# A change to a kernel

A Trainium2 kernel in raw Bass. Each change is traced through the code before it is run; then its result is given, and at the end why.

## The inputs

From the reference program:

~~~python
kernel_name = 'mk_adaln_d1_jaxref_r4_82917f'
_drawn_inputs = setup_inputs
def setup_inputs(seed: int=0):
    np.random.seed(seed)
    _w = jnp.asarray
    def _L0_attn_setup():
        import jax, jax.numpy as jnp
        import numpy as np
        B, S, DIN, DIM = (1, 1024, 256, 256)
        NH, NKV = (16, 4)
        HD = DIM // NH
        GS = NH // NKV
        key = jax.random.key(seed)
        ks = jax.random.split(key, 5)
        def w(k, shape, fan_in):
            return jax.random.normal(k, shape, jnp.float32) * fan_in ** (-0.5)
        return {'x': jax.random.normal(ks[0], (B, S, DIN), jnp.float32), 'wq': w(ks[1], (DIM, DIN), DIN), 'wk': w(ks[2], (NKV * HD, DIN), DIN), 'wv': w(ks[3], (NKV * HD, DIN), DIN), 'wo': w(ks[4], (DIM, DIM), DIM)}
    _L0_attn_in = _L0_attn_setup()
    def _L0_ffn_setup():
        import jax, jax.numpy as jnp
        import numpy as np
        HIDDEN = 256
        INTER = 1024
        key = jax.random.key(seed)
        k1, k2, k3, k4, k5 = jax.random.split(key, 5)
        hidden_states = jax.random.normal(k1, (4, 512, HIDDEN), dtype=jnp.float32)
        W1 = jax.random.normal(k2, (HIDDEN, INTER), dtype=jnp.float32) * (1.0 / np.sqrt(HIDDEN))
        b1 = jax.random.normal(k3, (INTER,), dtype=jnp.float32) * 0.02
        W2 = jax.random.normal(k4, (INTER, HIDDEN), dtype=jnp.float32) * (1.0 / np.sqrt(INTER))
        b2 = jax.random.normal(k5, (HIDDEN,), dtype=jnp.float32) * 0.02
        return {'hidden_states': hidden_states, 'W1': W1, 'b1': b1, 'W2': W2, 'b2': b2}
    _L0_ffn_in = _L0_ffn_setup()
    _L0_c = _w((lambda *s: np.random.randn(*s).astype(np.float32) * 0.05)(2, 256))
    _L0_wmod = _w((lambda *s: np.random.randn(*s).astype(np.float32) * 0.05)(256, 6 * 256) * 256 ** (-0.5))
    _d = {'L0_attn_x': _L0_attn_in['x'], 'L0_attn_wq': _L0_attn_in['wq'], 'L0_attn_wk': _L0_attn_in['wk'], 'L0_attn_wv': _L0_attn_in['wv'], 'L0_attn_wo': _L0_attn_in['wo'], 'L0_ffn_W1': _L0_ffn_in['W1'], 'L0_ffn_b1': _L0_ffn_in['b1'], 'L0_ffn_W2': _L0_ffn_in['W2'], 'L0_ffn_b2': _L0_ffn_in['b2'], 'L0_c': _L0_c, 'L0_wmod': _L0_wmod}
    _x0 = _d['L0_attn_x']
    _d['L0_attn_x'] = jax.random.normal(jax.random.fold_in(jax.random.key(seed), 1), (2, 2048, 256), dtype=_x0.dtype)
    del _x0
    return _d
def setup_inputs(seed=0):
    import zlib
    import numpy as np
    out = dict(_drawn_inputs(seed))
    spreads = {}
    factors = {'L0_ffn_b1': 8.0, 'L0_ffn_b2': 8.0}
    for name, (base, spread) in spreads.items():
        noise = np.random.default_rng([zlib.crc32(name.encode()), seed]).standard_normal(out[name].shape)
        drawn = base * np.exp(spread * noise) if base else spread * noise
        out[name] = jnp.asarray(drawn.astype(out[name].dtype))
    for name, factor in factors.items():
        out[name] = (out[name] * factor).astype(out[name].dtype)
    return out
~~~

## The kernel

This version passes the check below. Parts that the changes do not touch are left out, as marked.

~~~python
from contextlib import ExitStack
import numpy as np
import concourse.bass as bass
from concourse import mybir
F32 = mybir.dt.float32
F32R = mybir.dt.float32r
BF16 = mybir.dt.bfloat16
ACT = mybir.ActivationFunctionType
ALU = mybir.AluOpType
AX_X = mybir.AxisListType.X
B, S, D = 2, 2048, 256
HEADS, GROUPS, HD = 16, 4, 16
GH = HEADS // GROUPS
INTER = 1024
EPS = 1e-5
SCALE = float(HD) ** -0.5
P = 128
CHUNK = 512
CT = CHUNK // P
CHUNKS = S // CHUNK
TILES = S // P
DH = D // P
MT = INTER // P
HALF_HEADS = HEADS // DH
Q_PARTS = (0, 0, 0, 1, 1, 2)
K_PARTS = (0, 1, 2, 0, 1, 0)
ROWS = len(Q_PARTS) * HD
SHIFT_ROWS = ROWS + 2
VW = 32
RING = 3
BEGUN = 1
DMA = 16
NEG = -3.0e38
BANKS = 8
MISC = 7
SCORE_BANKS = (0, 1, 2)
MAX_BANKS = (3, 4, 5)
OUT_BANK = 6
SPLIT = ("q", "kv", "up")
PIECES = {"q": DH, "kv": DH, "wo": 2, "up": DH, "down": MT}
LEAD = 2.8
SCALES = 6
PROBS = 3
VALUES = 1.9
XN = 1
def columns(c, j):
    return CHUNK - max(0, j - CT * c) * P
def te_time(step):
    if step[0] == "scores":
        return columns(step[1], step[3])
    if step[0] == "values":
        return 4 * columns(step[1], step[3])
    if step[0] == "fill":
        return (3 if step[1] in SPLIT else 4) * CHUNK if step[1] in PIECES else 2 * CHUNK
    return 0
def ve_time(step):
    _, c, _, _, i, k = step
    return CHUNK + 64 if k < c else (i + 1) * P + 64
WINDOW = 16
HOP = 150
ROW_DMA = 2300
class Model:
    def __init__(self):
        self.pe = self.act = self.dve = self.pool = 0.0
        self.done = {}
        self.exps, self.frees, self.scored = [], [], {}
        self.bank = 0.0
    def get(self, *key):
        return self.done.get(key, float("inf"))
    def ready(self, step):
        kind = step[0]
# ... lines 72 to 102 left out
        if kind in ("xn1", "xn2"):
# ... lines 104 to 108 left out
        _, what, c, n, piece = step
        when = [self.bank + HOP if piece == 0 else 0]
        if what in ("xT", "hT"):
# ... lines 112 to 127 left out
    def on_act(self, width, ready):
        self.act = max(self.act, ready + HOP) + 52 + 0.83 * width
        return self.act
    def on_dve(self, width, ready):
        self.dve = max(self.dve, ready + HOP) + 65 + 1.04 * width
        return self.dve
    def take(self, step):
        kind, ready = step[0], self.ready(step)
# ... lines 136 to 163 left out
        elif kind in ("ln1", "ln2"):
# ... lines 165 to 167 left out
        elif kind in ("xn1", "xn2"):
# ... lines 169 to 207 left out
    for place, step in enumerate(plan):
# ... lines 209 to 213 left out
        _, _, q = min((max(model.ready(q[-1][1]), model.pe), q[-1][0], n) for n, q in enumerate(queues)
                      if q and q[-1][0] <= first + WINDOW)
# ... lines 216 to 218 left out
def make_plan():
    def fill(what, c, count):
        return [("fill", what, c, n, p) for n in range(count) for p in range(PIECES.get(what, 1))]
    def maxima(c, g):
        return [("max", c, g, m, i, k) for m in range(GH) for i in range(CT) for k in range(c + 1)]
    def project(c):
        steps = fill("kv", c, 1) + fill("q", c, 1) + [("middle", "kv", c, 0)]
        return steps + fill("q", c, DH)[DH:] + [("middle", "q", c, 0)] + fill("v", c, 1) + [("middle", "q", c, 1)]
    def stats(kind, c):
        return [(kind, c, i) for i in range(CT)]
# ... lines 229 to 233 left out
    def spread(steps, begin, end):
        for n, step in enumerate(steps):
            placed.append((begin + (n + 0.5) * (end - begin) / len(steps), len(placed), step))
# ... lines 237 to 293 left out
        middle.insert(spot, ("scale", n))
    middle = [("load", CHUNKS - 1), ("load_back",), ("shifts", 1)] + fit(middle)
    end = CHUNKS - 1
    maxima_0 = maxima(0, 0)
    loads = [("load", c) for c in range(CHUNKS - 1)]
    rows = [("negmax", 0, 0), ("maxrows", 0, 0)]
    intro = loads + stats("ln1", 0) + fill("mod", 0, 1) + [("shifts", 0)] + stats("xn1", 0) + fill("xT", 0, DH)
    intro += [("split", "qkv")] + project(0) + fill("gate", 0, B) + [("split", "up")] + maxima_0 + rows
    turn = {}
    for ahead_too in (True, False):
        def ahead(steps):
            return steps if ahead_too else []
        up, down = fill("up", end, MT), fill("down", end, CT // 2)
        steps = ahead(loads + stats("ln1", 0) + [("shifts", 0)]) + [("fill", "oT", *rounds[-1], 0)]
# ... lines 308 to 316 left out
def ends(step):
    return step[0] == "fill" and step[4] == PIECES.get(step[1], 1) - 1
class Tally:
    def __init__(self, sections, count, base=0, chosen=None):
        self.base, self.upto, total = base, [], []
        for sec, steps in enumerate(sections):
            upto, sum_ = {}, 0
            for step in steps:
                sum_ += count(step) if count else step in chosen[sec]
                upto[step] = sum_
            self.upto.append(upto)
            total.append(sum_)
        self.intro, self.body = total[0], total[1]
    def value(self, sec, b, k):
        if sec == INTRO:
            return self.base + k
        return b * self.body + (self.intro + self.base + k)
    def before(self, sec, b):
        return self.value(sec, b, 0)
    def at(self, sec, b, step, plus=0):
        return self.value(sec, b, self.upto[sec][step] + plus)
INTRO, BODY, LAST = range(3)
def banks(sections):
    found, ring = [], (MISC,) + SCORE_BANKS
    for steps in sections:
        units = [n for n, s in enumerate(steps) if s[0] == "values"]
        here, turn = {}, 0
        for n, step in enumerate(steps):
            if step[0] == "fill" and step[:4] not in here:
                beside = units and n < units[-1]
                here[step[:4]] = MISC if beside else ring[turn % len(ring)]
                turn += not beside
        found.append(here)
    return found
def adaln_block(nc, x, w_q, w_kv, w_o, w_up, b_up, w_down, b_down, cond, w_mod, out):
# ... lines 352 to 356 left out
    def steps(kind, *rest):
        return lambda s: s[:1 + len(rest)] == (kind, *rest)
    def tally(select, by=1, base=0):
        return Tally(sections, lambda s: by if select(s) else 0, base)
    def last_tile(s, *kinds):
        return s[0] in kinds and s[2] == CT - 1
    def splits(s):
        return ends(s) and s[1] in ("q", "kv")
    def column(s):
        return s[3] if s[1] == "q" else DH
    fills = tally(ends, base=BEGUN)
    drains = []
    for bank in range(BANKS):
# ... lines 370 to 380 left out
    lns = tally(lambda s: last_tile(s, "ln1", "ln2"), 3)
    norms = tally(lambda s: last_tile(s, "ln1", "ln2"))
    rstds = tally(lambda s: last_tile(s, "ln1", "ln2"), 2)
    xns = tally(lambda s: last_tile(s, "xn1", "xn2"))
# ... lines 385 to 391 left out
    shifted = [tally(steps("shifts", n)) for n in range(2)]
    with ExitStack() as ctx:
        def sb(name, shape, dt=F32):
            return ctx.enter_context(nc.sbuf_tensor(name, shape, dt))
        def sem(name):
            return ctx.enter_context(nc.semaphore(name))
        psum = ctx.enter_context(nc.psum_tensor("psum", [P, BANKS, CHUNK], F32))
        wq = [sb(f"wq{n}", [P, DH, D], F32R) for n in range(2)]
        wkv = [sb(f"wkv{n}", [P, DH, P], F32R) for n in range(2)]
        wup = [sb(f"wup{n}", [P, DH, INTER], F32R) for n in range(2)]
        bup = sb("bup", [P, MT])
# ... lines 403 to 405 left out
        cnd = sb("cnd", [P, DH, B])
# ... lines 407 to 410 left out
        mod = sb("mod", [P, 2, 2 * DH, B])
        shifts = sb("shifts", [P, 2, 2 * DH])
        gate = sb("gate", [P, B, 2 * D])
# ... lines 414 to 419 left out
        stats = sb("stats", [P, CT, 6])
# ... lines 421 to 439 left out
        probs = sb("probs", [P, PROBS, GH, CHUNK])
        o_sb = sb("o_sb", [P, CHUNK])
        inv_sum = sb("inv_sum", [P, CT, GH])
        ctx_tok = sb("ctx_tok", [P, CT, GROUPS, GH * HD])
        ctxT = sb("ctxT", [P, DH, CHUNK])
        relu = sb("relu", [P, MT, CHUNK])
        wmod = relu[:, 0:6, :].rearrange("p m n -> p (m n)").rearrange("p (k n) -> p k n", k=DH)
        gate_pos, gate_abs = relu[:, 6, :], relu[:, 7, :]
        wup_raw = probs[:, 0].rearrange("p h n -> p (h n)").rearrange("p (k n) -> p k n", k=DH)
        wq_raw = probs[:, 1, 0].rearrange("p (k n) -> p k n", k=DH)
        wkv_raw = probs[:, 1, 1, 0:DH * P].rearrange("p (k n) -> p k n", k=DH)
        s_cond = sem("cond_loaded")
        s_bup = sem("bup_loaded")
        s_wmod = sem("wmod_loaded")
        s_wq = sem("wq_loaded")
        s_wup = sem("wup_loaded")
        s_wback = sem("w_back_loaded")
        s_x = [sem(f"x_loaded{c}") for c in range(CHUNKS)]
        s_stack = [sem(f"stack_loaded{n}") for n in range(DH + 1)]
        s_negrow = sem("neg_rows_in_stack")
        s_out = [sem(f"out_stored{c}") for c in range(CHUNKS)]
        s_fill = sem("fill_ready")
# ... lines 462 to 465 left out
        s_scores = sem("scores_ready")
        s_exp = sem("exp_done")
# ... lines 468 to 476 left out
        s_mod = sem("mod_ready")
        s_shifts = [sem(f"shifts{n}_ready") for n in range(2)]
        s_gate = sem("gate_steps")
# ... lines 480 to 486 left out
        s_w_hi = sem("weight_high_part_ready")
        s_w = sem("weight_parts_ready")
# ... lines 489 to 495 left out
        def unit_columns(c, j):
            return max(0, j - CT * c) * P
        def slices(m, n=P):
            return slice(m * n, (m + 1) * n)
        def fill_end(what, c, n):
            return ("fill", what, c, n, PIECES.get(what, 1) - 1)
        def shape_oT(bank):
            return psum[:, bank, :].rearrange("p (i m v) -> p i m v", i=CT, m=GH)
        def batch_of(sec, b, step):
            ahead = step[0] == "shifts" and step[1] == 0 or step[0] == "ln1" and step[1] == 0 \
                or step[0] == "load" and step[1] < CHUNKS - 1
            return b + 1 if sec == BODY and ahead else b
        def ring_wait(eng, semaphore, tally, sec, b, n):
            eng.wait_ge(semaphore, tally.value(sec, b, max(n + 1, RING)))
        def wait_drained(eng, sec, b, what, c, n):
            bank = bank_in[sec][("fill", what, c, n)]
            eng.wait_ge(s_drained[bank], drains[bank].at(sec, b, fill_end(what, c, n)))
        def wait_filled(eng, sec, b, step):
            eng.wait_ge(s_fill, fills.at(sec, b, step))
        def wait_apart(eng, semaphore, value):
            eng.wait_ge(semaphore, value)
            eng.sem_inc(s_apart, 1)
        def split_weights(which):
            return [(wkv, wkv_raw), (wq, wq_raw)] if which == "qkv" else [(wup, wup_raw)]
        block = ctx.enter_context(nc.Block())
        @block.sync
        def _(sp):
            for s in s_out + s_stack + [s_negrow]:
                sp.sem_inc(s, DMA)
            for s in s_drained + [s_fill, s_o]:
                sp.sem_inc(s, BEGUN)
            def emit(sec, b):
                for step in sections[sec]:
                    kind = step[0]
                    if kind == "load_back":
                        sp.wait_ge(s_fill, fills.before(sec, b))
                        sp.dma_start(wo_g[:], w_o.rearrange("(k p) n -> p k n", p=P)).then_inc(s_wback, DMA)
                        sp.dma_start(bdown_g[:], b_down.partition_broadcast(P)).then_inc(s_wback, DMA)
                        sp.dma_start(wdown_g[:], w_down.rearrange("(k p) n -> p k n", p=P)).then_inc(s_wback, DMA)
                    elif kind == "load":
                        c, of = step[1], batch_of(sec, b, step)
                        sp.wait_ge(s_out[c], 2 * DMA * of + DMA)
                        sp.dma_start(xs[:, c], x[bass.ds(of, 1), slices(c, CHUNK), :]
                                     .rearrange("a (t p) d -> p (a t) d", p=P)).then_inc(s_x[c], DMA)
                    elif splits(step) or kind == "middle":
                        what, c = step[1:3]
                        n = column(step)
                        parts = Q_PARTS if n < DH else K_PARTS
                        ready = ((0, s_hi),) if splits(step) else ((1, s_mid), (2, s_lo))
                        for p, written in ready:
                            sp.wait_ge(written, projections.at(sec, b, fill_end(*step[1:4])))
                            for r in (r for r, q in enumerate(parts) if q == p):
                                if n < DH:
                                    sp.dma_start(q_stack[slices(r, HD), c % 2, slices(n, HALF_HEADS), :],
                                                 part[p][:, n, :]).then_inc(s_stack[n], DMA)
                                else:
                                    sp.dma_start(k_stack[slices(r, HD), :, slices(c, CHUNK)],
                                                 part[p][P // 2:P, n, :]).then_inc(s_stack[n], DMA)
                    elif kind == "maxrows":
                        _, c, g = step
                        sp.wait_ge(s_max_free, frees.at(sec, b, step))
                        sp.dma_start(q_stack[ROWS:SHIFT_ROWS, c % 2, slices(g, GH), :],
                                     neg_rows[:]).then_inc(s_negrow, DMA)
                    elif ends(step) and step[1] == "down":
                        _, _, c, n, _ = step
                        wait_drained(sp, sec, b, "down", c, n)
                        sp.dma_start(out[bass.ds(b, 1), slices(2 * c + n, CHUNK // 2), :]
                                     .rearrange("a (t p) d -> p (a t) d", p=P),
                                     xs[:, c, slices(n, 2), :]).then_inc(s_out[c], DMA)
            emit(INTRO, 0)
            with sp.Fori(0, B - 1) as b:
                emit(BODY, b)
            emit(LAST, B - 1)
            for c in range(CHUNKS):
                sp.wait_ge(s_out[c], 2 * DMA * B + DMA)
        @block.gpsimd
        def _(pool):
# ... lines 573 to 584 left out
            nc.gpsimd.memset(values[:], 1.0).then_inc(s_const, 1)
            pool.wait_ge(s_const, 7)
            pool.wait_ge(s_cexp, 1)
            nc.gpsimd.tensor_scalar(cnd_r[:], cnd_e[:], 1.0, None, ALU.add).then_inc(s_csteps, 1)
            pool.wait_ge(s_csteps, 1)
            nc.gpsimd.tensor_tensor(cnd_e[:], cnd_r[:], mone[:], ALU.pow).then_inc(s_csteps, 1)
            pool.wait_ge(s_csteps, 2)
            nc.gpsimd.tensor_tensor(silu[:], cnd[:], cnd_e[:], ALU.mult).then_inc(s_silu, 1)
            pool.wait_ge(s_silu, 1)
            nc.gpsimd.tensor_copy(silu_rep[:], silu[:].unsqueeze(3).to_broadcast([P, DH, B, P])).then_inc(s_rep, 1)
            def emit(sec, b):
                for step in sections[sec]:
                    kind = step[0]
                    if last_tile(step, "ln1", "ln2"):
                        pool.wait_ge(s_var, norms.at(sec, b, step))
                        nc.gpsimd.tensor_tensor(rstd[:], var_eps[:], mhalf[:], ALU.pow).then_inc(s_rstd, 1)
                        pool.wait_ge(s_rstd, rstds.at(sec, b, step, -1))
                        nc.gpsimd.tensor_tensor(shift[:], neg_mean[:], rstd[:], ALU.mult).then_inc(s_rstd, 1)
                    elif last_tile(step, "xn2"):
                        c = step[1]
                        pool.wait_ge(s_xn, xns.at(sec, b, step))
                        if c == 0:
                            pool.wait_ge(s_scaled, scaled.at(sec, b, ("scale", 1)))
                        nc.gpsimd.tensor_tensor(xs[:, c], xs[:, c],
                                                bdown_g[:].unsqueeze(1).to_broadcast([P, CT, D]),
                                                ALU.add).then_inc(s_bias, 1)
                    elif kind == "scale":
                        n = step[1]
                        if n == 0:
                            pool.wait_ge(s_gate, 5 * B)
                            wait_apart(pool, s_wback, 3 * DMA * b + 3 * DMA)
                        ga, gb = (gate[:, bass.ds(b, 1), slices(k, D)] for k in range(2))
                        if n == 0:
                            nc.gpsimd.tensor_tensor(wo_g[:], wo_g[:], ga.to_broadcast([P, DH, D]),
                                                    ALU.mult).then_inc(s_scaled, 1)
                        elif n == 1:
                            nc.gpsimd.tensor_tensor(bdown_g[:].unsqueeze(1), bdown_g[:].unsqueeze(1), gb,
                                                    ALU.mult).then_inc(s_scaled, 1)
                        else:
                            k = slices(n - 2, MT // (SCALES - 2))
                            nc.gpsimd.tensor_tensor(wdown_g[:, k, :], wdown_g[:, k, :],
                                                    gb.to_broadcast([P, MT // (SCALES - 2), D]),
                                                    ALU.mult).then_inc(s_scaled, 1)
                    elif kind == "middle":
                        n = column(step)
                        pool.wait_ge(s_mid, projections.at(sec, b, fill_end(*step[1:])))
                        nc.gpsimd.tensor_tensor(part[2][:, n, :], rest[:, n, :], part[1][:, n, :],
                                                ALU.subtract).then_inc(s_lo, 1)
                    elif kind == "scores" and step[1:4] in diagonal and step[4] % 2:
                        _, c, g, j, h = step
                        u, first = unit_no[(c, g, j)], unit_columns(c, j)
                        wait_apart(pool, s_exp, exps.at(sec, b, step))
                        p = probs[:, u % PROBS, h - 1:h + 1, first:first + P]
                        nc.gpsimd.affine_select(out=p, in_=p, compare_op=ALU.is_ge, fill=0.0, base=0,
                                                pattern=[[0, 2], [1, P]],
                                                channel_multiplier=-1).then_inc(s_masked, 1)
            emit(INTRO, 0)
            with pool.Fori(0, B - 1) as b:
                emit(BODY, b)
            emit(LAST, B - 1)
        @block.scalar
        def _(act):
            for k in range(DH):
                act.dma_start(cnd[:, k, :], cond[slices(k), :]).then_inc(s_cond, DMA)
            for w, src, done in ((wmod, w_mod, s_wmod), (wq_raw, w_q, s_wq), (wkv_raw, w_kv, s_wq), (wup_raw, w_up, s_wup)):
                act.dma_start(w, src.rearrange("(k p) n -> p k n", p=P)).then_inc(done, DMA)
            act.dma_start(bup[:], b_up).then_inc(s_bup, DMA)
            act.sem_inc(s_exp, RING)
            act.wait_ge(s_cond, DH * DMA)
            nc.scalar.activation(cnd_e[:], cnd[:], ACT.Exp, scale=-1.0).then_inc(s_cexp, 1)
            def split_high(sec, b, step, n):
                act.wait_ge(s_stack[n], stacks[n].at(sec, b, step, -DMA * len(Q_PARTS)))
                wait_filled(act, sec, b, step)
                bank = bank_in[sec][step[:4]]
                nc.scalar.activation(part[0][:, n, :], psum[:, bank, :], ACT.Copy).then_inc(s_hi, 1)
            def emit(sec, b):
                for step in sections[sec]:
                    kind = step[0]
                    if kind == "scores":
                        _, c, g, j, h = step
                        u, first = unit_no[(c, g, j)], unit_columns(c, j)
                        n = u * GH + h
                        act.wait_ge(s_scores, scores.at(sec, b, step))
                        nc.scalar.activation(probs[:, u % PROBS, h, first:], psum[:, SCORE_BANKS[n % RING], first:],
                                             ACT.Exp, scale=SCALE).then_inc(s_exp, 1)
                    elif kind in ("xn1", "xn2"):
                        _, c, i = step
                        if i == 0:
                            act.wait_ge(s_rstd, rstds.at(sec, b, ("ln" + kind[2], c, CT - 1)))
                            act.wait_ge(s_fill, fills.at(sec, b, step))
                        last = nc.scalar.activation(xn[:, i, :], xs[:, c, i, :], ACT.Identity,
                                                    scale=rstd[:, i:i + 1], bias=shift[:, i:i + 1])
                        if i == CT - 1:
                            last.then_inc(s_xn, 1)
                    elif kind == "values" and step[3] == CT * (step[1] + 1) - 1:
                        act.wait_ge(s_pv, rounds.at(sec, b, step))
                        nc.scalar.activation(o_sb[:], psum[:, OUT_BANK, :], ACT.Copy).then_inc(s_o, 1)
                    elif kind == "split":
                        if step[1] == "qkv":
                            act.wait_ge(s_wq, 2 * DMA)
                        else:
                            act.wait_ge(s_wup, DMA)
                            act.wait_ge(s_bup, DMA)
                        for parts, raw in split_weights(step[1]):
                            nc.scalar.activation(parts[0][:], raw, ACT.Copy).then_inc(s_w_hi, 1)
                    elif kind == "middle":
                        wait_drained(act, sec, b, *step[1:])
                        n = column(step)
                        nc.scalar.activation(part[1][:, n, :], rest[:, n, :], ACT.Copy).then_inc(s_mid, 1)
                    if not ends(step):
                        continue
                    _, what, c, n, _ = step
                    bank = bank_in[sec][step[:4]]
                    src, done = psum[:, bank, :], s_drained[bank]
                    if what in ("xT", "hT"):
                        norm = ("xT", "hT").index(what)
                        if c == 0:
                            act.wait_ge(s_shifts[norm], shifted[norm].at(sec, b, ("shifts", norm)))
                        wait_filled(act, sec, b, step)
                        nc.scalar.activation(hT[:, n, :], src, ACT.Identity, scale=shifts[:, norm, DH + n:DH + n + 1],
                                             bias=shifts[:, norm, n:n + 1]).then_inc(done, 1)
                        wait_drained(act, sec, b, what, c, n)
                        nc.scalar.activation(h_parts[0][:, n, :], hT[:, n, :], ACT.Copy).then_inc(s_h_hi, 1)
                    elif what == "q":
                        split_high(sec, b, step, n)
                    elif what == "kv":
                        wait_filled(act, sec, b, step)
                        nc.scalar.activation(vT[:], psum[0:P // 2, bank, :], ACT.Copy).then_inc(s_vT, 1)
                        split_high(sec, b, step, DH)
                    elif what == "ctxT":
                        wait_filled(act, sec, b, step)
                        nc.scalar.activation(ctxT[:, n, :], src, ACT.Copy).then_inc(done, 1)
                    elif what == "up":
                        wait_filled(act, sec, b, step)
                        nc.scalar.activation(relu[:, n, :], src, ACT.Relu, bias=bup[:, n:n + 1]).then_inc(done, 1)
            emit(INTRO, 0)
            with act.Fori(0, B - 1) as b:
                emit(BODY, b)
            emit(LAST, B - 1)
        @block.vector
        def _(dve):
            dve.sem_inc(s_max_free, RING)
            pair_of_ones = float(np.array([0x3F803F80], np.uint32).view(np.float32)[0])
            nc.vector.memset(k_stack[ROWS:SHIFT_ROWS, :, :].bitcast(F32), pair_of_ones).then_inc(s_const, 1)
            def emit(sec, b):
                for step in sections[sec]:
                    kind = step[0]
                    if kind == "max":
# ... lines 733 to 736 left out
                        if k < c:
                            dve.wait_ge(s_max_ready, maxes.at(sec, b, step))
                            nc.vector.tensor_reduce(to, psum[:, bank, :], AX_X, ALU.max).then_inc(s_max_free, 1)
                        else:
                            wide = (i + 1) * P
                            wait_apart(dve, s_max_ready, maxes.at(sec, b, step))
                            nc.vector.tensor_tensor_reduce(scratch[:, n % RING, 0:wide], psum[:, bank, 0:wide],
                                                           causal[:, CHUNK - wide:], 1.0, NEG, ALU.add, ALU.max,
                                                           to).then_inc(s_max_free, 1)
                    elif kind == "negmax":
                        _, c, g = step
# ... lines 748 to 750 left out
                        dve.wait_ge(s_neg, negs.at(sec, b, step, -2))
                        nc.vector.tensor_copy(neg_parts[:, 0], neg_max[:]).then_inc(s_neg, 1)
                        dve.wait_ge(s_neg, negs.at(sec, b, step, -1))
                        nc.vector.tensor_tensor(neg_parts[:, 1], neg_max[:], neg_parts[:, 0],
                                                ALU.subtract).then_inc(s_neg, 1)
                    elif kind == "maxrows":
                        _, c, g = step
                        n = maxes.upto[sec][step] - 1
                        dve.wait_ge(s_negrow, negrows.at(sec, b, step, -DMA))
                        dve.wait_ge(s_max_ready, maxes.at(sec, b, step))
                        nc.vector.tensor_copy(neg_rows[:], psum[:].bitcast(BF16)[0:2 * GH * CT, MAX_BANKS[n % RING], 0:P])\
                            .then_inc(s_max_free, 1)
                    elif kind in ("ln1", "ln2"):
                        _, c, i = step
                        if kind == "ln1":
                            dve.wait_ge(s_x[c], DMA * batch_of(sec, b, step) + DMA)
                        else:
                            wait_drained(dve, sec, b, "wo", c, i // 2)
                        last = nc.vector.bn_stats(stats[:, i, :], xs[:, c, i, :])
                        if i == CT - 1:
                            last.then_inc(s_ln, 1)
                            wait_apart(dve, s_ln, lns.at(sec, b, step, -2))
                            for t in range(CT):
                                last = nc.vector.bn_aggr(mv[:, t, :], stats[:, t, :])
                            last.then_inc(s_ln, 1)
                            dve.wait_ge(s_ln, lns.at(sec, b, step, -1))
                            nc.vector.tensor_scalar(neg_mean[:], mv[:, :, 0], -1.0, None, ALU.mult).then_inc(s_ln, 1)
                            nc.vector.tensor_scalar(var_eps[:], mv[:, :, 1], EPS, None, ALU.add).then_inc(s_var, 1)
                    elif kind == "split":
                        for n, (parts, raw) in enumerate(split_weights(step[1])):
                            dve.wait_ge(s_w_hi, n + 1 if step[1] == "qkv" else 3)
                            nc.vector.tensor_tensor(parts[1][:], raw, parts[0][:].bitcast(F32),
                                                    ALU.subtract).then_inc(s_w, 1)
                    elif kind == "shifts":
                        norm = step[1]
                        if sec == INTRO:
                            dve.wait_ge(s_mod, 2)
                        elif norm == 0:
                            wait_drained(dve, sec, b, "xT", CHUNKS - 1, DH - 1)
                        else:
                            bank = bank_in[BODY][("fill", "hT", CHUNKS - 1, DH - 1)]
# ... lines 792 to 797 left out
                        continue
                    _, what, c, n, _ = step
                    bank = bank_in[sec][step[:4]]
                    done = s_drained[bank]
                    if what == "mod":
                        wait_filled(dve, sec, b, step)
                        of = psum[:, bank, 0:4 * DH * B].rearrange("p (a s e) -> p a s e", a=2, s=2)
                        to = mod[:].rearrange("p a (s h) e -> p a s (h e)", s=2)
                        nc.vector.tensor_copy(to[:, :, 0, :], of[:, :, 0, :]).then_inc(s_mod, 1)
                        nc.vector.tensor_scalar(to[:, :, 1, :], of[:, :, 1, :], 1.0, None, ALU.add).then_inc(s_mod, 1)
                        dve.wait_ge(s_mod, 2)
                        dve.sem_inc(done, 1)
                    elif what == "gate":
                        wait_filled(dve, sec, b, step)
                        if n > 0:
                            dve.wait_ge(s_gate, 5 * n)
                        nc.vector.tensor_scalar(gate_pos, psum[:, bank, :], 0.0, 2.0, ALU.is_ge,
                                                ALU.mult).then_inc(s_gate, 1)
                        nc.vector.tensor_copy(gate[:, n], psum[:, bank, :]).then_inc(s_gate, 1)
                        dve.wait_ge(s_gate, 5 * n + 2)
                        dve.sem_inc(done, 1)
                        nc.vector.scalar_tensor_tensor(gate_abs, gate[:, n], -1.0, gate[:, n], ALU.mult,
                                                       ALU.max).then_inc(s_gate, 1)
                        dve.wait_ge(s_gate, 5 * n + 3)
                        nc.vector.tensor_scalar(gate_abs, gate_abs, 0.25, None, ALU.max).then_inc(s_gate, 1)
                        dve.wait_ge(s_gate, 5 * n + 4)
                        nc.vector.scalar_tensor_tensor(gate[:, n], gate_pos, -1.0, gate_abs, ALU.add,
                                                       ALU.mult).then_inc(s_gate, 1)
                    elif splits(step):
                        n = column(step)
                        dve.wait_ge(s_hi, projections.at(sec, b, step))
                        nc.vector.tensor_tensor(rest[:, n, :], psum[:, bank, :], part[0][:, n, :],
                                                ALU.subtract).then_inc(done, 1)
                    elif what == "v":
                        wait_filled(dve, sec, b, step)
# ... lines 833 to 835 left out
                    elif what == "oT":
                        o = shape_oT(bank)
                        wait_filled(dve, sec, b, step)
                        nc.vector.reciprocal(inv_sum[:], o[:, :, :, HD]).then_inc(s_inv, 1)
                        dve.wait_ge(s_inv, oTs.at(sec, b, step))
                        nc.vector.tensor_tensor(ctx_tok[:, :, n, :].rearrange("p i (m d) -> p i m d", m=GH),
                                                o[:, :, :, 0:HD],
                                                inv_sum[:].unsqueeze(3).to_broadcast([P, CT, GH, HD]),
                                                ALU.mult).then_inc(done, 1)
                    elif what in ("xT", "hT"):
                        dve.wait_ge(s_h_hi, hs.at(sec, b, step))
                        nc.vector.tensor_tensor(h_parts[1][:, n, :], hT[:, n, :], h_parts[0][:, n, :].bitcast(F32),
                                                ALU.subtract).then_inc(s_h, 1)
                    elif what in ("wo", "down"):
                        if what == "down":
# ... lines 851 to 853 left out
                        nc.vector.tensor_tensor(to, psum[:, bank, :].rearrange("p (t d) -> p t d", t=2), to,
                                                ALU.add).then_inc(done, 1)
            emit(INTRO, 0)
            with dve.Fori(0, B - 1) as b:
                emit(BODY, b)
            emit(LAST, B - 1)
        @block.tensor
        def _(pe):
            pe.wait_ge(s_const, 7)
            pe.wait_ge(s_wmod, DMA)
            def split_product(to, w, h, start, stop):
                nc.tensor.matmul(to, w[0], h[0], start=start, stop=False)
                nc.tensor.matmul(to, w[1], h[0], start=False, stop=False)
                return nc.tensor.matmul(to, w[0], h[1], start=False, stop=stop)
            def emit(sec, b):
                for step in sections[sec]:
# ... lines 870 to 903 left out
                    elif kind == "max":
# ... lines 905 to 907 left out
                        if (m, i, k) == (0, 0, 0) and g in (0, GROUPS // DH):
                            half = g // (GROUPS // DH)
                            for what, n_, col in (("q", half, half), ("kv", 0, DH)):
                                pe.wait_ge(s_stack[col], stacks[col].before(sec, b) if c == 0 and g
                                           else stacks[col].at(sec, b, fill_end(what, c, n_)))
                        ring_wait(pe, s_max_free, maxes, sec, b, n)
# ... lines 914 to 928 left out
                    bank = bank_in[sec][step[:4]]
                    to = psum[:, bank, :]
                    if piece == 0:
                        pe.wait_ge(s_drained[bank], drains[bank].at(sec, b, fill_end(what, c, n), -1))
                    if what == "mod":
                        pe.wait_ge(s_silu, 1)
                        for col, (which, half) in enumerate((w, h) for w in (0, 1, 3, 4) for h in range(DH)):
                            for k in range(DH):
                                last = nc.tensor.matmul(to[:, slices(col, B)], wmod[:, k, slices(which * DH + half)],
                                                        silu[:, k, :], start=(k == 0), stop=(k == DH - 1))
                    elif what == "gate":
                        pe.wait_ge(s_rep, 1)
                        for col, which in enumerate((2, 5)):
# ... lines 942 to 945 left out
                    elif what in ("xT", "hT"):
                        pe.wait_ge(s_xn, xns.at(sec, b, ("xn1" if what == "xT" else "xn2", c, CT - 1)))
                        for i in range(CT):
                            last = nc.tensor.transpose(to[:, slices(i)], xn[:, i, slices(n)], ident[:])
                    elif what in ("q", "kv"):
                        if what == "kv":
                            pe.wait_ge(s_h, hs.at(sec, b, fill_end("xT", c, piece)))
                        if what == "kv" and sec == INTRO:
                            pe.wait_ge(s_w, 2)
                        w = [w[:, piece, slices(n)] for w in (wq if what == "q" else wkv)]
                        last = split_product(to, w, [h[:, piece, :] for h in h_parts], piece == 0, piece == DH - 1)
# ... lines 957 to 1000 left out
def kernel(L0_attn_x, L0_attn_wq, L0_attn_wk, L0_attn_wv, L0_attn_wo, L0_ffn_W1, L0_ffn_b1, L0_ffn_W2, L0_ffn_b2,
# ... lines 1002 to 1004 left out
    def by_channel(w, heads):
        return w.reshape(heads, HD, D).transpose(1, 0, 2).reshape(heads * HD, D)
    wq = np.asarray(L0_attn_wq).reshape(DH, HALF_HEADS * HD, D)
    w_q = np.concatenate([by_channel(w, HALF_HEADS) for w in wq], 0).T
    w_kv = np.concatenate([np.asarray(L0_attn_wv), by_channel(np.asarray(L0_attn_wk), GROUPS)], 0).T
# ... lines 1010 to 1017 left out
    args = [nc.dram_tensor(name, a.shape, mybir.dt.from_np(a.dtype), kind="ExternalInput").ap()
            for name, a in arrays.items()]
    out = nc.dram_tensor("out", (B, S, D), F32, kind="ExternalOutput").ap()
# ... lines 1021 to 1024 left out
~~~

## The check

Each version is built for the chip and then run in the instruction-level simulator with its race detector on. The run must end, and the outputs must be finite and agree with the reference within bounds. A version can fail by a data race, a semaphore race, a deadlock, NaN or inf, wrong values, a read of memory that it has not written, or a refusal by the build. The simulator fills memory that was never written with NaN and refuses most reads of bytes that still belong to an earlier tile.

## Change 1, to the kernel above

~~~diff
--- before.py
+++ after.py
@@ -297,8 +297,9 @@
     maxima_0 = maxima(0, 0)
     loads = [("load", c) for c in range(CHUNKS - 1)]
     rows = [("negmax", 0, 0), ("maxrows", 0, 0)]
-    intro = loads + stats("ln1", 0) + fill("mod", 0, 1) + [("shifts", 0)] + stats("xn1", 0) + fill("xT", 0, DH)
-    intro += [("split", "qkv")] + project(0) + fill("gate", 0, B) + [("split", "up")] + maxima_0 + rows
+    intro = loads[:1] + stats("ln1", 0) + [("split", "qkv")] + fill("mod", 0, 1) + [("shifts", 0)] + stats("xn1", 0)
+    intro += fill("xT", 0, DH) + loads[1:] + project(0) + fill("mod", 0, 2)[1:] + fill("gate", 0, B)
+    intro += [("gates",), ("split", "up")] + maxima_0 + rows
     turn = {}
     for ahead_too in (True, False):
         def ahead(steps):
@@ -336,6 +337,7 @@
     def at(self, sec, b, step, plus=0):
         return self.value(sec, b, self.upto[sec][step] + plus)
 INTRO, BODY, LAST = range(3)
+GATE_STEPS = 5
 def banks(sections):
     found, ring = [], (MISC,) + SCORE_BANKS
     for steps in sections:
@@ -444,15 +446,13 @@
         ctxT = sb("ctxT", [P, DH, CHUNK])
         relu = sb("relu", [P, MT, CHUNK])
         wmod = relu[:, 0:6, :].rearrange("p m n -> p (m n)").rearrange("p (k n) -> p k n", k=DH)
-        gate_pos, gate_abs = relu[:, 6, :], relu[:, 7, :]
-        wup_raw = probs[:, 0].rearrange("p h n -> p (h n)").rearrange("p (k n) -> p k n", k=DH)
-        wq_raw = probs[:, 1, 0].rearrange("p (k n) -> p k n", k=DH)
-        wkv_raw = probs[:, 1, 1, 0:DH * P].rearrange("p (k n) -> p k n", k=DH)
+        gate_sign, gate_abs = relu[:, 0:B, :], relu[:, B:2 * B, :]
+        wup_raw = probs[:, PROBS - 1].rearrange("p h n -> p (h n)").rearrange("p (k n) -> p k n", k=DH)
+        wq_raw = probs[:, 0, 0].rearrange("p (k n) -> p k n", k=DH)
+        wkv_raw = probs[:, 0, 1, 0:DH * P].rearrange("p (k n) -> p k n", k=DH)
         s_cond = sem("cond_loaded")
-        s_bup = sem("bup_loaded")
-        s_wmod = sem("wmod_loaded")
-        s_wq = sem("wq_loaded")
-        s_wup = sem("wup_loaded")
+        s_wmod = [sem(f"wmod_loaded{n}") for n in range(2)]
+        s_raw = {which: sem(f"w_{which}_loaded") for which in ("qkv", "up")}
         s_wback = sem("w_back_loaded")
         s_x = [sem(f"x_loaded{c}") for c in range(CHUNKS)]
         s_stack = [sem(f"stack_loaded{n}") for n in range(DH + 1)]
@@ -516,7 +516,7 @@
             eng.wait_ge(semaphore, value)
             eng.sem_inc(s_apart, 1)
         def split_weights(which):
-            return [(wkv, wkv_raw), (wq, wq_raw)] if which == "qkv" else [(wup, wup_raw)]
+            return [(wkv, wkv_raw, w_kv), (wq, wq_raw, w_q)] if which == "qkv" else [(wup, wup_raw, w_up)]
         block = ctx.enter_context(nc.Block())
         @block.sync
         def _(sp):
@@ -537,6 +537,11 @@
                         sp.wait_ge(s_out[c], 2 * DMA * of + DMA)
                         sp.dma_start(xs[:, c], x[bass.ds(of, 1), slices(c, CHUNK), :]
                                      .rearrange("a (t p) d -> p (a t) d", p=P)).then_inc(s_x[c], DMA)
+                    elif kind == "split":
+                        for _, raw, src in split_weights(step[1]):
+                            sp.dma_start(raw, src.rearrange("(k p) n -> p k n", p=P)).then_inc(s_raw[step[1]], DMA)
+                        if step[1] == "up":
+                            sp.dma_start(bup[:], b_up).then_inc(s_raw["up"], DMA)
                     elif splits(step) or kind == "middle":
                         what, c = step[1:3]
                         n = column(step)
@@ -611,7 +616,7 @@
                     elif kind == "scale":
                         n = step[1]
                         if n == 0:
-                            pool.wait_ge(s_gate, 5 * B)
+                            pool.wait_ge(s_gate, GATE_STEPS)
                             wait_apart(pool, s_wback, 3 * DMA * b + 3 * DMA)
                         ga, gb = (gate[:, bass.ds(b, 1), slices(k, D)] for k in range(2))
                         if n == 0:
@@ -625,6 +630,21 @@
                             nc.gpsimd.tensor_tensor(wdown_g[:, k, :], wdown_g[:, k, :],
                                                     gb.to_broadcast([P, MT // (SCALES - 2), D]),
                                                     ALU.mult).then_inc(s_scaled, 1)
+                    elif kind == "gates":
+                        for n in range(B):
+                            wait_drained(pool, sec, b, "gate", 0, n)
+                        nc.gpsimd.tensor_scalar(gate_sign, gate[:], 0.0, 2.0, ALU.is_ge, ALU.mult).then_inc(s_gate, 1)
+                        pool.wait_ge(s_gate, 1)
+                        nc.gpsimd.tensor_scalar(gate_sign, gate_sign, -1.0, None, ALU.add).then_inc(s_gate, 1)
+                        pool.wait_ge(s_gate, 2)
+                        nc.gpsimd.tensor_tensor(gate_abs, gate_sign, gate[:], ALU.mult).then_inc(s_gate, 1)
+                        pool.wait_ge(s_gate, 3)
+                        nc.gpsimd.tensor_scalar(gate_abs, gate_abs, 0.25, None, ALU.max).then_inc(s_gate, 1)
+                        pool.wait_ge(s_gate, 4)
+                        nc.gpsimd.tensor_tensor(gate[:], gate_sign, gate_abs, ALU.mult).then_inc(s_gate, 1)
+                    elif step == ("split", "up"):
+                        pool.wait_ge(s_w_hi, 3)
+                        nc.gpsimd.tensor_tensor(wup[1][:], wup_raw, wup[0][:].bitcast(F32), ALU.subtract).then_inc(s_w, 1)
                     elif kind == "middle":
                         n = column(step)
                         pool.wait_ge(s_mid, projections.at(sec, b, fill_end(*step[1:])))
@@ -644,13 +664,12 @@
             emit(LAST, B - 1)
         @block.scalar
         def _(act):
-            for k in range(DH):
-                act.dma_start(cnd[:, k, :], cond[slices(k), :]).then_inc(s_cond, DMA)
-            for w, src, done in ((wmod, w_mod, s_wmod), (wq_raw, w_q, s_wq), (wkv_raw, w_kv, s_wq), (wup_raw, w_up, s_wup)):
-                act.dma_start(w, src.rearrange("(k p) n -> p k n", p=P)).then_inc(done, DMA)
-            act.dma_start(bup[:], b_up).then_inc(s_bup, DMA)
+            act.dma_start(cnd[:], cond.rearrange("(k p) b -> p k b", p=P)).then_inc(s_cond, DMA)
+            for n, columns_ in enumerate((slice(0, 2 * D), slice(2 * D, 6 * D))):
+                act.dma_start(wmod[:, :, columns_], w_mod.rearrange("(k p) n -> p k n", p=P)[:, :, columns_])\
+                    .then_inc(s_wmod[n], DMA)
             act.sem_inc(s_exp, RING)
-            act.wait_ge(s_cond, DH * DMA)
+            act.wait_ge(s_cond, DMA)
             nc.scalar.activation(cnd_e[:], cnd[:], ACT.Exp, scale=-1.0).then_inc(s_cexp, 1)
             def split_high(sec, b, step, n):
                 act.wait_ge(s_stack[n], stacks[n].at(sec, b, step, -DMA * len(Q_PARTS)))
@@ -664,6 +683,8 @@
                         _, c, g, j, h = step
                         u, first = unit_no[(c, g, j)], unit_columns(c, j)
                         n = u * GH + h
+                        if u == PROBS - 1 and h == 0:
+                            act.wait_ge(s_w, 3)
                         act.wait_ge(s_scores, scores.at(sec, b, step))
                         nc.scalar.activation(probs[:, u % PROBS, h, first:], psum[:, SCORE_BANKS[n % RING], first:],
                                              ACT.Exp, scale=SCALE).then_inc(s_exp, 1)
@@ -680,12 +701,8 @@
                         act.wait_ge(s_pv, rounds.at(sec, b, step))
                         nc.scalar.activation(o_sb[:], psum[:, OUT_BANK, :], ACT.Copy).then_inc(s_o, 1)
                     elif kind == "split":
-                        if step[1] == "qkv":
-                            act.wait_ge(s_wq, 2 * DMA)
-                        else:
-                            act.wait_ge(s_wup, DMA)
-                            act.wait_ge(s_bup, DMA)
-                        for parts, raw in split_weights(step[1]):
+                        act.wait_ge(s_raw[step[1]], 2 * DMA)
+                        for parts, raw, _ in split_weights(step[1]):
                             nc.scalar.activation(parts[0][:], raw, ACT.Copy).then_inc(s_w_hi, 1)
                     elif kind == "middle":
                         wait_drained(act, sec, b, *step[1:])
@@ -714,6 +731,9 @@
                     elif what == "ctxT":
                         wait_filled(act, sec, b, step)
                         nc.scalar.activation(ctxT[:, n, :], src, ACT.Copy).then_inc(done, 1)
+                    elif what == "gate":
+                        wait_filled(act, sec, b, step)
+                        nc.scalar.activation(gate[:, n], src, ACT.Copy).then_inc(done, 1)
                     elif what == "up":
                         wait_filled(act, sec, b, step)
                         nc.scalar.activation(relu[:, n, :], src, ACT.Relu, bias=bup[:, n:n + 1]).then_inc(done, 1)
@@ -776,9 +796,9 @@
                             dve.wait_ge(s_ln, lns.at(sec, b, step, -1))
                             nc.vector.tensor_scalar(neg_mean[:], mv[:, :, 0], -1.0, None, ALU.mult).then_inc(s_ln, 1)
                             nc.vector.tensor_scalar(var_eps[:], mv[:, :, 1], EPS, None, ALU.add).then_inc(s_var, 1)
-                    elif kind == "split":
-                        for n, (parts, raw) in enumerate(split_weights(step[1])):
-                            dve.wait_ge(s_w_hi, n + 1 if step[1] == "qkv" else 3)
+                    elif step == ("split", "qkv"):
+                        for n, (parts, raw, _) in enumerate(split_weights("qkv")):
+                            dve.wait_ge(s_w_hi, n + 1)
                             nc.vector.tensor_tensor(parts[1][:], raw, parts[0][:].bitcast(F32),
                                                     ALU.subtract).then_inc(s_w, 1)
                     elif kind == "shifts":
@@ -801,28 +821,11 @@
                     done = s_drained[bank]
                     if what == "mod":
                         wait_filled(dve, sec, b, step)
-                        of = psum[:, bank, 0:4 * DH * B].rearrange("p (a s e) -> p a s e", a=2, s=2)
-                        to = mod[:].rearrange("p a (s h) e -> p a s (h e)", s=2)
-                        nc.vector.tensor_copy(to[:, :, 0, :], of[:, :, 0, :]).then_inc(s_mod, 1)
-                        nc.vector.tensor_scalar(to[:, :, 1, :], of[:, :, 1, :], 1.0, None, ALU.add).then_inc(s_mod, 1)
-                        dve.wait_ge(s_mod, 2)
+                        of = psum[:, bank, 0:2 * DH * B].rearrange("p (s h e) -> p s h e", s=2, h=DH)
+                        nc.vector.tensor_copy(mod[:, n, 0:DH], of[:, 0]).then_inc(s_mod, 1)
+                        nc.vector.tensor_scalar(mod[:, n, DH:], of[:, 1], 1.0, None, ALU.add).then_inc(s_mod, 1)
+                        dve.wait_ge(s_mod, 2 * n + 2)
                         dve.sem_inc(done, 1)
-                    elif what == "gate":
-                        wait_filled(dve, sec, b, step)
-                        if n > 0:
-                            dve.wait_ge(s_gate, 5 * n)
-                        nc.vector.tensor_scalar(gate_pos, psum[:, bank, :], 0.0, 2.0, ALU.is_ge,
-                                                ALU.mult).then_inc(s_gate, 1)
-                        nc.vector.tensor_copy(gate[:, n], psum[:, bank, :]).then_inc(s_gate, 1)
-                        dve.wait_ge(s_gate, 5 * n + 2)
-                        dve.sem_inc(done, 1)
-                        nc.vector.scalar_tensor_tensor(gate_abs, gate[:, n], -1.0, gate[:, n], ALU.mult,
-                                                       ALU.max).then_inc(s_gate, 1)
-                        dve.wait_ge(s_gate, 5 * n + 3)
-                        nc.vector.tensor_scalar(gate_abs, gate_abs, 0.25, None, ALU.max).then_inc(s_gate, 1)
-                        dve.wait_ge(s_gate, 5 * n + 4)
-                        nc.vector.scalar_tensor_tensor(gate[:, n], gate_pos, -1.0, gate_abs, ALU.add,
-                                                       ALU.mult).then_inc(s_gate, 1)
                     elif splits(step):
                         n = column(step)
                         dve.wait_ge(s_hi, projections.at(sec, b, step))
@@ -860,7 +863,6 @@
         @block.tensor
         def _(pe):
             pe.wait_ge(s_const, 7)
-            pe.wait_ge(s_wmod, DMA)
             def split_product(to, w, h, start, stop):
                 nc.tensor.matmul(to, w[0], h[0], start=start, stop=False)
                 nc.tensor.matmul(to, w[1], h[0], start=False, stop=False)
@@ -932,7 +934,8 @@
                         pe.wait_ge(s_drained[bank], drains[bank].at(sec, b, fill_end(what, c, n), -1))
                     if what == "mod":
                         pe.wait_ge(s_silu, 1)
-                        for col, (which, half) in enumerate((w, h) for w in (0, 1, 3, 4) for h in range(DH)):
+                        pe.wait_ge(s_wmod[n], DMA)
+                        for col, (which, half) in enumerate((3 * n + w, h) for w in range(2) for h in range(DH)):
                             for k in range(DH):
                                 last = nc.tensor.matmul(to[:, slices(col, B)], wmod[:, k, slices(which * DH + half)],
                                                         silu[:, k, :], start=(k == 0), stop=(k == DH - 1))
~~~

### Trace

1. Hunks in order.
   - `intro`: one load first, `("split","qkv")` before `mod`, `mod` in two fills, the other loads later, and a new `("gates",)`.
   - `GATE_STEPS = 5`.
   - Aliases: `gate_sign = relu[:,0:2]`, `gate_abs = relu[:,2:4]`, `wup_raw` in `probs[:,2]`, `wq_raw`/`wkv_raw` in `probs[:,0]`. Semaphores become `s_wmod[2]` and `s_raw{qkv,up}`.
   - `split_weights` returns triples.
   - SP loads raw weights and `bup`.
   - Pool: the `scale` wait, the five-step `gates`, the subtract for `up`.
   - ACT: one `cnd` load, two `wmod` loads, `wait_ge(s_w, 3)` at unit 2, the gate copy.
   - DVE: only the qkv split; `mod` per half; gate block removed.
   - PE: `s_wmod` waited per `mod` fill.

2. Fill banks in the intro. `ring` is (7,0,1,2), and `units` is empty, so `turn += not beside` adds 1 each time. New order: mod0→7, xT0→0, xT1→1, kv→2, q0→7, q1→0, v→1, mod1→2, gate0→7, gate1→0. Each fill at piece 0 waits `s_drained[bank]` to the value before its own drain. Bank 7 is drained by DVE (mod0), DVE (q0), then ACT (gate0); each PE wait sits between two drains, so increments from different engines stay ordered.

3. Does each drain still add one? `mod` ends in `dve.sem_inc(done, 1)`; gate now has `ACT.Copy).then_inc(done, 1)`. One per fill. The tallies in `drains` are partly left out (370 to 380) and not judged.

4. `mod` shapes. Fill n uses `which` = 3n+w: 0,1 then 3,4, PSUM columns (w,h,e) = 8 floats. `of` is `[P,2,2,2]`; `mod[:, n, 0:DH]` and `mod[:, n, DH:]` are `[P,2,2]`. The old layout `a (s h) e` is the same. Four start groups share the bank, but each closes before the next and uses its own columns; by the Trainium skill's PSUM page a start clears written bits, not data, so finished columns survive.

5. Does `wmod` arrive in time? The first DMA covers columns 0:512, which holds parts 0 and 1. The second covers 512:1536, which holds parts 2 to 5. mod0 waits `s_wmod[0]`, mod1 waits `s_wmod[1]`. Gate uses 2 and 5 and follows mod1 on PE, so the second wait covers it.

6. `("shifts",0)` in the intro waits `s_mod` 2. mod1's two increments come later on DVE in program order, so only mod0 can meet it. mod1 waits 4 before its `sem_inc`, and `("shifts",1)` comes in the body on the same engine after that wait. Closed.

7. `wmod` overwritten by gates? `relu[:,0:4]` covers all of the k=0 row and 512 floats of k=1. Pool first runs `wait_drained(pool, ..., "gate", 0, n)` for n=0,1. That drain follows ACT's `wait_filled`, and PE's matmuls complete in program order, mod1 included. No reader of `wmod` remains.

8. Gate arithmetic. (g≥0)·2, then −1 gives ±1; times g gives |g|; max 0.25; times sign. The old form was (2·[g≥0]−1)·max(|g|,0.25), the same. Shapes are all `[P,2,512]`, all SBUF, so Pool touches no PSUM. Waits 1,2,3,4 stand between the dependent steps, and `scale` waits 5. `s_gate` has Pool as its only incrementer.

9. Could later `up` activations overwrite `relu` during gates? `scale` 0 on Pool waits `s_gate` ≥ 5 before `wo_g` is scaled; wo, hT and up depend on that. PE's wait for `s_scaled` is in the left-out `emit` lines; the dependency itself is not new.

10. Raw weights. SP issues two qkv DMAs on `s_raw["qkv"]`; ACT waits 32, the full sum. For `up`, one weight DMA and `bup` give 32, so `bup` is covered too. `wup_raw` is 4·512 = 2048 = 2·1024 floats; `wq_raw` 512; `wkv_raw` 256. All fit.

11. `probs[:,0]` reused by unit 0. DVE's qkv subtract increments `s_w` to 2; PE waits `s_w` 2 at kv in the intro; ACT's exponent waits `s_scores`. So ACT's write follows DVE's read. Could Pool's `s_w` increment meet that 2? It needs `s_w_hi` 3, which ACT makes after the gate copies, which need PE gates behind that wait. No.

12. `probs[:,2]` reused by unit 2. Pool reads `wup_raw` in the `up` subtract and increments `s_w` to 3; ACT has `if u == PROBS - 1 and h == 0: act.wait_ge(s_w, 3)`. Heads of a unit presumably run from h=0, as `n = u * GH + h` numbers them. Later body trips find 3 already. The same wait orders `wup[1]` before anything ACT feeds to `up`.

13. Deadlock? SP: load 0, qkv, loads, stack DMAs (waiting on `s_hi`, `s_mid`, `s_lo`), then up. ACT: exp, qkv split, xn1, xT, project, gate copies, up split. Pool: silu chain, rstd, middles, gates, up subtract. DVE: ln1, qkv split, mod0, shifts. PE: mod0 needs silu, from ACT's early exp. xn1's fill wait is BEGUN+1, met by mod0. No cycle appears.

14. Fall-through. `("gates",)` has no index 1. SP's `splits(step)` tests `ends` first, `last_tile` tests the kind first, and `kind == "values" and step[3]` short-circuits. DVE with `("split","up")` reaches the `ends` test and continues. PE's dispatch and `take` are left out; not guessed.

15. gate1 in score bank 0. Old code put gate0 in bank 2 and gate1 in 7, both drained by DVE before `maxima_0`, so the DVE chain through `maxrows` also ordered them before scores. Now ACT reads bank 0 for gate1, and DVE no longer waits on it. Does PE's first score, into bank 0, wait for that read? `s_exp` is preset to RING, so `ring_wait` alone would pass at 3. The score branch lies in the left-out `emit` lines. The body also rotates fills through banks 0 to 2 with ACT drains, such as `ctxT` and `up`, before the next trip's scores, which points to a wait on `s_drained` there, but no printed line shows it.

16. `cnd` by one DMA: `(k p) b -> p k b` gives `[128,2,2]`, matching `cnd`; ACT waits 16, the full count. `wup[1]` from Pool has SBUF operands of equal `[P,2,1024]` shape, with the same F32R output as the DVE form.

17. Forecast: no printed line yields a fault. The riskiest new access with a visible closing line is unit 2's write over `wup_raw`, closed by `act.wait_ge(s_w, 3)`. The residual risk is a PSUM conflict in bank 0 between gate1's ACT copy and the first score, whose wait is unseen. A pass is expected.

Verdict before the run: it passes the check (chance of passing: 72 in 100).

### Result

The version passed the check.

## Why change 1 passed

A near version failed with a data race:

~~~text
RaceCondition: Single-core race (core 0)
WRITE(probs) without proper synchronization with prior op READ(probs) which is Pool instruction #29, but this WRITE is only synchronized with Pool instructions through #23.
Prior Instruction I-470 :  PL TensorTensor wait:S[weight_high_part_ready]>=3 out=[dt.float32r@wup1_set:[[2048, 128], [1, 2048]]] in=[dt.float32@probs_set:[[6144, 128], [1, 2048]], dt.float32@wup0_set:[[2048, 128], [1, 2048]]] op=AluOpType.subtract  update:S[weight_parts_ready]++1
[cut]
~~~

From that version to this one:

~~~diff
--- before.py
+++ after.py
@@ -448,7 +448,7 @@
         wmod = relu[:, 0:6, :].rearrange("p m n -> p (m n)").rearrange("p (k n) -> p k n", k=DH)
         gate_sign, gate_abs = relu[:, 0:B, :], relu[:, B:2 * B, :]
-        wup_raw = probs[:, 0].rearrange("p h n -> p (h n)").rearrange("p (k n) -> p k n", k=DH)
-        wq_raw = probs[:, 1, 0].rearrange("p (k n) -> p k n", k=DH)
-        wkv_raw = probs[:, 1, 1, 0:DH * P].rearrange("p (k n) -> p k n", k=DH)
+        wup_raw = probs[:, PROBS - 1].rearrange("p h n -> p (h n)").rearrange("p (k n) -> p k n", k=DH)
+        wq_raw = probs[:, 0, 0].rearrange("p (k n) -> p k n", k=DH)
+        wkv_raw = probs[:, 0, 1, 0:DH * P].rearrange("p (k n) -> p k n", k=DH)
         s_cond = sem("cond_loaded")
         s_wmod = [sem(f"wmod_loaded{n}") for n in range(2)]
@@ -684,4 +684,6 @@
                         u, first = unit_no[(c, g, j)], unit_columns(c, j)
                         n = u * GH + h
+                        if u == PROBS - 1 and h == 0:
+                            act.wait_ge(s_w, 3)
                         act.wait_ge(s_scores, scores.at(sec, b, step))
                         nc.scalar.activation(probs[:, u % PROBS, h, first:], psum[:, SCORE_BANKS[n % RING], first:],
~~~

The change moves the `up` subtract from the Vector engine to Pool, where it still reads `wup_raw`, an alias of `probs`. Probability slots in `probs` are later overwritten by the scalar engine's `ACT.Exp`. In the old kernel DVE did that read before `maxima_0` and `rows` in its own order. Scores likely follow `maxrows`, though the score branch is left out.

On Pool that order no longer helps. The near version kept `wup_raw = probs[:, 0]`, the slot of unit 0, and had no `s_w` wait before the exponent. The message names the read, I-470, Pool's subtract with 2048 elements of `probs`. It says the later write is synchronized with Pool only through #23, while the read is #29. The writer is cut; likely it is unit 0's exponent.

This version places `wup_raw` in `probs[:, PROBS - 1]`. ACT runs `act.wait_ge(s_w, 3)` at `u == PROBS - 1 and h == 0`. The count of 3 needs DVE's two increments and Pool's one, so the read is complete. The deciding rule, that a write must be ordered after an earlier read by another engine, comes from the message. Slot 0 now holds the qkv copies, closed by PE's `pe.wait_ge(s_w, 2)` before `s_scores`. Moving the slot without the wait is not run.

On a chip. No chip run of this version is shown, and a pass in the simulator leaves that open.

The trace in hindsight. The forecast was right. Step 12 decided it, with step 11 for slot 0. Recounted: the bank order 7, 0, 1, 2, 7, 0, 1, 2, 7, 0; 2048 floats for `wup_raw`; 512 floats of `wmod`'s second row under the gates; `s_w` reaching 3.

Steps 3, 9, 13, 14 and 15 rested partly on left-out lines, and step 12's "presumably run from h=0" was a guess. The pass settles, for the simulator only, that step 15's bank 0 overlap was not reported and that step 13 missed no deadlock. It does not show which unseen line orders gate1's read before the first score.

To carry over. When a read of a staging alias moves to another engine, check that the next writer of those bytes is ordered after the new reader, as by a wait, its own or through a chain of other engines' waits, on a semaphore that counts the new reader, since the old engine's program order no longer covers it.
